# A change to a kernel

A Trainium2 kernel in raw Bass. Each change is traced through the code before it is run; then its result is given, and at the end why.

## The inputs

The reference program's inputs, by name, type and shape:

~~~text
x: float32 [64, 128, 256]
ctx_1024: float32 [64, 128, 256]
mask_BxS2_ik0: int32 [64, 128]
mask_BxS2_bk0: bool [64, 128]
L0_attn_in_proj_w: float32 [1312, 256]
L0_attn_conv_w: float32 [512, 1, 4]
L0_attn_conv_b: float32 [512]
L0_attn_A_log: float32 [32]
L0_attn_Dp: float32 [32]
L0_attn_dt_bias: float32 [32]
L0_attn_norm_w: float32 [512]
L0_attn_out_proj_w: float32 [256, 512]
L0_xattn_Wq: float32 [256, 256]
L0_xattn_bq: float32 [256]
L0_xattn_Wk: float32 [256, 256]
L0_xattn_bk: float32 [256]
L0_xattn_Wv: float32 [256, 256]
L0_xattn_bv: float32 [256]
L0_ffn_Wr: float32 [256, 16]
L0_ffn_Wg: float32 [16, 256, 128]
L0_ffn_Wu: float32 [16, 256, 128]
L0_ffn_Wd: float32 [16, 128, 256]
L0_ffn_Sg: float32 [256, 256]
L0_ffn_Su: float32 [256, 256]
L0_ffn_Sd: float32 [256, 256]
L1_attn_w_qkv: float32 [256, 768]
L1_attn_w_proj: float32 [256, 256]
L1_xattn_ln_x_w: float32 [256]
L1_xattn_ln_x_b: float32 [256]
L1_xattn_ln_l_w: float32 [256]
L1_xattn_ln_l_b: float32 [256]
L1_xattn_Wq: float32 [256, 512]
L1_xattn_Wkv: float32 [256, 1024]
L1_xattn_q_scale: float32 [64]
L1_xattn_k_scale: float32 [64]
L1_xattn_Wo: float32 [512, 256]
L1_xattn_ln_o_w: float32 [256]
L1_xattn_ln_o_b: float32 [256]
L1_ffn_weight: float32 [256, 256]
~~~

## The kernel

This version passes the check below. Parts that the changes do not touch are left out, as marked.

~~~python
from contextlib import ExitStack
import numpy as np
import concourse.bass as bass
from concourse import mybir
F32 = mybir.dt.float32
BF16 = mybir.dt.bfloat16
F16 = mybir.dt.float16
I32 = mybir.dt.int32
U32 = mybir.dt.uint32
U8 = mybir.dt.uint8
ACT = mybir.ActivationFunctionType
ALU = mybir.AluOpType
AX = mybir.AxisListType
NB, T, D = 64, 128, 256
P = 128
DC = D // P
DI, NH, HP, NS, NCONV = 512, 32, 16, 128, 4
IC = DI // P
AH, AW = 16, 16
NG = AH // 4
NE, FF, FS = 16, 128, 256
NBLK = NE + FS // FF
XH, XW = 8, 64
LN_EPS, RMS_EPS, L2_EPS, Q_EPS = 1e-5, 1e-5, 1e-12, 1e-8
MASK0 = 10000.0
NEG = -1e30
ROUND = 1.5 * 2.0 ** 23
CHAIN0, CHAIN1 = 38, 19
PCHAIN0, PCHAIN1 = 3, 9
def two_layers(nc, x_d, ctx_d, m0_d, m1_d, w_in, conv_w, conv_b, a_log, d_p, dt_bias, norm_w, w_out,
               wq0, bq0, wk0, bk0, wv0, bv0, w_r, w_g, w_u, w_d, s_g, s_u, s_d, w_qkv, w_proj,
               lnx_w, lnx_b, lnl_w, lnl_b, wq1, wkv1, q_sc, k_sc, wo1, lno_w, lno_b, w_tern, out_d):
    with ExitStack() as ctx:
        def sb(name, shape, dt=F32):
            return ctx.enter_context(nc.sbuf_tensor(name, shape, dt))
        PER = {}
        SEM = {}
        BASE = {"out_done": 16}
        def sig(name, per=1):
            SEM[name] = ctx.enter_context(nc.semaphore(name))
            PER[name] = per
        def share(names):
            sig(names[0], len(names))
            for k, n in enumerate(names):
                SEM[n], PER[n], BASE[n] = SEM[names[0]], len(names), k
        def at(name, b, k=1):
            return b * PER[name] + k + BASE.get(name, 0)
        Win = sb("Win", [P, DC, 2 * DI + 2 * NS + NH])
        Wout = sb("Wout", [P, IC, D])
        Wq0 = sb("Wq0", [P, DC, D])
# ... lines 51 to 65 left out
        Wql = sb("Wql", [P, DC, XH * XW])
        Wkvl = sb("Wkvl", [P, DC, 2 * XH * XW])
        Wol = sb("Wol", [P, IC, D])
        Wtq = sb("Wtq", [P, DC, D], BF16)
        wscale = sb("wscale", [P, 4])
        convw = sb("convw", [P, IC, NCONV])
        convb = sb("convb", [P, IC])
        normw = sb("normw", [P, IC])
        Aneg = sb("Aneg", [P, NH])
        Dpb = sb("Dpb", [P, NH])
        dtb = sb("dtb", [P, NH])
        qks = sb("qks", [P, 2])
        lnx = sb("lnx", [P, 2, DC])
        lnl = sb("lnl", [P, 2, DC])
        lno = sb("lno", [P, 2, D])
        ident = sb("ident", [P, P])
        identb = sb("identb", [P, P], BF16)
        triu = sb("triu", [P, P])
        strict = sb("strict", [P, P])
        causal = sb("causal", [P, 4, P], BF16)
        ones = sb("ones", [P, P])
        onesb = sb("onesb", [1, P], BF16)
        iota = sb("iota", [P, NE])
        half_pow = sb("half_pow", [P, XH])
        eps = sb("eps", [P, 2])
        x = sb("x", [P, D])
        ctx0 = sb("ctx0", [P, D])
        mask0i = sb("mask0i", [1, T], I32)
        mrow = sb("mrow", [P, NG, T], F16)
        big0 = sb("big0", [P, 6144])
        xn0 = sb("xn0", [P, D])
        xT0 = sb("xT0", [P, DC, T])
# ... lines 98 to 101 left out
        th0 = sb("th0", [P, DI])
        xs2 = sb("xs2", [P, IC, T])
        bcT = sb("bcT", [P, 2, T])
        cbm = sb("cbm", [P, T])
        dts = sb("dts", [P, 8, NH])
        xdt = sb("xdt", [P, DI])
        ss0 = sb("ss0", [P, 4])
# ... lines 109 to 143 left out
        A = [ctx.enter_context(nc.psum_tensor(f"A{i}", [P, 512], F32)) for i in range(4)]
        B = [ctx.enter_context(nc.psum_tensor(f"B{i}", [P, 512], F32)) for i in range(4)]
        def cut(t, at, c):
            return t[:, at:at + c * P].rearrange("p (c t) -> p c t", c=c)
        Wt = cut(big0, 0, 2 * DC).rearrange("p (c h) t -> p c (h t)", c=DC)
        y2 = xc[:, :, :].rearrange("p c t -> p (c t)")
        sq0 = xs2[:, :, :].rearrange("p c t -> p (c t)")
        xD, yT, ctxT, o0, x2 = th0, cut(xdt, 0, IC), cut(gz, 0, DC), xn0, x1
        QT0, KT0 = cut(big0, 4096, NG), cut(big0, 4608, DC)
        thf, hg, hh, hT = (big0[:, 512 * k:512 * k + 512] for k in range(4))
        QT1, KT1 = qlT, klT[:, 0, :].rearrange("p (c t) -> p c t", c=DC)
        sq1, qn = big1[:, 2048:2560], big1[:, 512:1024]
        kn = big1[:, 1024:2048].rearrange("p (c n) -> p c n", c=2)
        olT, o1, oT1, lT, fo, xf = cut(big1, 512, IC), xn1, xT1, xT1, l5, l5
        R = big0[:, 0:4096].rearrange("p (h t) -> p h t", t=T)
        Ed = [big0[:, 4096 + 512 * i:4608 + 512 * i].rearrange("p (h t) -> p h t", t=T) for i in range(2)]
        Mh = [big0[:, 5120 + 512 * i:5632 + 512 * i].rearrange("p (h t) -> p h t", t=T) for i in range(2)]
        Yt = big0[:, 0:1024]
        S0 = big0[:, 0:2048].rearrange("p (j g k) -> p j g k", j=4, g=NG)
        PT0 = big0[:, 2048:4096].rearrange("p (j g q) -> p j g q", j=4, g=NG)
        S1 = big1[:, 0:2048].rearrange("p (j g k) -> p j g k", j=4, g=NG)
        PT1 = big1[:, 2048:4096].rearrange("p (j g q) -> p j g q", j=4, g=NG)
        for n, per in (("x_in", 16), ("ctx0_in", 16), ("mask0_in", 16), ("ctx1_in", 16), ("mask1_in", 16), ("out_done", 16)):
            sig(n, per)
        for LNS in (("ln1", "ln2", "ln3"), ("ln4", "lnc", "ln5", "ln6", "lno", "ln7")):
            for what in ("var", "rstd", "xn"):
                share([f"{n}_{what}" for n in LNS])
            for what in ("Tps", "T"):
                share([f"{n}_{what}" for n in LNS if n not in ("ln5", "lno", "ln7")])
        for n, per in (("ip", 3), ("bcT", 1), ("xpad", 1), ("tz", 1), ("dt_abs", 1), ("dt_pre", 1),
                       ("dt_exp", 1), ("a", 1), ("R", 4), ("conv", 1), ("conv_th", 1), ("xs2", 1), ("CB", 1),
                       ("cbm", 1), ("xsT", 1), ("xdt", 1), ("arg", 8), ("E", 8), ("M", 8), ("Yk", 8), ("Yt", 2), ("Yb", 2), ("y2", 1), ("ss", 1),
                       ("rms", 1), ("yg", 1), ("yTps", 1), ("yT", 1), ("mamba", 1), ("x1", 1),
                       ("ctxTps", 1), ("ctxT", 1), ("mrow", 1), ("qk0", 3), ("q0c", 1), ("k0c", 1), ("v0c", 1), ("S0", 4), ("S0max", 4), ("P0", 4),
                       ("PT0ps", 4), ("PT0v", 2), ("PT0s", 2), ("PV0", 2), ("OT0", 1), ("x2", 1),
                       ("rout", 1), ("rmax", 1), ("rexp", 1), ("cw", 1), ("gu", 10), ("gth", 5), ("hh", 5),
                       ("hTps", 5), ("hT", 5), ("down", 1), ("x3", 1)):
            sig(n, per)
        for n, per in (("qk1", 3), ("q1c", 1), ("k1c", 1), ("v1c", 1), ("S1", 4), ("S1max", 4), ("P1", 4), ("PT1ps", 4), ("PT1v", 2), ("PT1s", 2), ("PV1", 2), ("OT1", 1),
                       ("o1", 1), ("oT1ps", 1), ("oT1", 1), ("proj1", 1), ("x4", 1), ("mrow1", 1),
# ... lines 184 to 193 left out
        for n in ("passed_SP", "passed_DVE", "passed_Pool"):
            sig(n)
        for n in ("w_in", "pads", "consts", "dve_setup", "act_setup", "pe_setup"):
            sig(n, 0)
        steps = {"dve0": 0, "dve1": 0, "pool0": 0, "pool1": 0}
        def link(eng, name, b, ins, bare=False):
            if name in steps:
                steps[name] += 1
            ins.then_inc(SEM[name], 1)
            eng.wait_ge(SEM[name], at(name, b, steps.get(name, 1)))
            if bare:
                eng.sem_inc(SEM[f"passed_{eng.engine.name}"], 1)
        def weave(gen0, gen1, order=None):
            gens = (gen0, gen1)
            come_to = [next(g, None) if g else None for g in gens]
            for layer, name in order or ORDER:
                while come_to[layer] == name:
                    come_to[layer] = next(gens[layer], None)
            assert come_to == [None, None], come_to
            for n in ("dve0", "dve1", "pool0", "pool1"):
                assert steps[n] in (0, PER[n]), (n, steps[n])
                steps[n] = 0
        def program(eng, first, layer0, layer1):
            weave(first(0), None, [(0, "ln1"), (0, "ln1a"), (0, "ln1n")])
            weave(layer0(0, 1), None)
            with eng.Fori(0, NB - 2) as i:
                weave(layer0(i + 1, i + 2), layer1(i))
            weave(layer0(NB - 1, None), layer1(NB - 2))
            weave(None, layer1(NB - 1))
        WOVEN = """
# ... lines 224 to 231 left out
        ORDER = [(k % 2, step) for k, run in enumerate(WOVEN.split("|")) for step in run.split()]
        Pl = big1[:, 0:2048].rearrange("p (k n) -> p k n", k=4)
        PTl = big1[:, 2048:4096].rearrange("p (k n) -> p k n", k=4)
        BANKS_DONE = (0, 2, 1, 3)
        def head_at(k, i):
            return 2 * (2 * (k % 2) + i) + k // 2
# ... lines 238 to 242 left out
            def load(dst, src, slow=False):
                nonlocal n_w
                sp.dma_start(dst, src, allow_slow_non_contiguous=slow).then_inc(SEM["w_in"], 16)
                n_w += 16
            def chunks(dst, src):
                load(dst[:, :, :], src.rearrange("(c p) n -> p c n", p=P))
# ... lines 249 to 288 left out
            def in0(b, first=False):
                if not first:
                    sp.wait_ge(SEM["x1"], at("x1", b, 0))
                sp.dma_start(x[:, :], x_d[bass.ds(b, 1)].rearrange("a p d -> (a p) d")).then_inc(SEM["x_in"], 16)
                if not first:
                    sp.wait_ge(SEM["ctxTps"], at("ctxTps", b, 0))
                sp.dma_start(ctx0[:, :], ctx_d[bass.ds(b, 1)].rearrange("a p d -> (a p) d")).then_inc(SEM["ctx0_in"], 16)
                if not first:
                    sp.wait_ge(SEM["mrow"], at("mrow", b, 0))
                sp.dma_start(mask0i[:, :], m0_d[bass.ds(b, 1), :]).then_inc(SEM["mask0_in"], 16)
            def in1(b, first=False):
                if not first:
                    sp.wait_ge(SEM["lnc_xn"], at("lnc_xn", b - 1))
                sp.dma_start(ctx1[:, :], ctx_d[bass.ds(b, 1)].rearrange("a p d -> (a p) d")).then_inc(SEM["ctx1_in"], 16)
                if not first:
                    sp.wait_ge(SEM["mrow1"], at("mrow1", b, 0))
                    sp.sem_inc(SEM["passed_SP"], 1)
                sp.dma_start(mask1i[:, :], m1_d[bass.ds(b, 1), :]).then_inc(SEM["mask1_in"], 16)
            def out1(b):
                sp.wait_ge(SEM["x6"], at("x6", b))
                sp.dma_start(out_d[bass.ds(b, 1)].rearrange("a p d -> (a p) d"), x6[:, :]).then_inc(SEM["out_done"], 16)
# ... lines 310 to 321 left out
        def _(pool):
# ... lines 323 to 329 left out
            g.memset(half_pow[:], -0.5)
            g.memset(eps[:, 0:1], LN_EPS)
            g.memset(eps[:, 1:2], 16.0 * RMS_EPS)
            g.memset(cw[:], 0.5)
            g.memset(onesb[:], 1.0)
            g.memset(causal[:], 0.0)
            g.memset(ident[:], 0.0)
            g.memset(identb[:], 0.0)
            g.memset(triu[:], 1.0)
            g.memset(strict[:], 1.0)
            g.memset(ones[:], 1.0).then_inc(SEM["pads"], 1)
            pool.wait_ge(SEM["pads"], 1)
            g.affine_select(out=ident[:, :], in_=ident[:, :], compare_op=ALU.not_equal, fill=1.0, base=0,
                            pattern=[[-1, P]], channel_multiplier=1)
            g.affine_select(out=identb[:, :], in_=identb[:, :], compare_op=ALU.not_equal, fill=1.0, base=0,
                            pattern=[[-1, P]], channel_multiplier=1)
            g.affine_select(out=triu[:, :], in_=triu[:, :], compare_op=ALU.is_ge, fill=0.0, base=0,
                            pattern=[[1, P]], channel_multiplier=-1)
            g.affine_select(out=strict[:, :], in_=strict[:, :], compare_op=ALU.is_gt, fill=0.0, base=0,
                            pattern=[[-1, P]], channel_multiplier=1)
            g.affine_select(out=causal[:, :, :], in_=causal[:, :, :], compare_op=ALU.is_ge, fill=NEG, base=0,
                            pattern=[[0, 4], [-1, P]], channel_multiplier=1)
            g.iota(iota[:, :], pattern=[[1, NE]], base=0, channel_multiplier=0,
                   allow_small_or_imprecise_dtypes=True).then_inc(SEM["consts"], 1)
            def rstd(n, mv, b, c):
                pool.wait_ge(SEM[f"{n}_var"], at(f"{n}_var", b))
                link(pool, c, b, g.tensor_tensor(mv[:, 2:3], mv[:, 1:2], eps[:, 0:1], ALU.add))
                g.tensor_tensor(mv[:, 3:4], mv[:, 2:3], half_pow[:, 0:1], ALU.pow).then_inc(SEM[f"{n}_rstd"], 1)
            def first(b):
                yield "ln1"
                rstd("ln1", mv0, b, "ln1_eps")
            def layer0(b, following):
                yield "cv1"
                pool.wait_ge(SEM["a"], at("a", b))
                for k in range(4):
                    h = slice(8 * k, 8 * k + 8)
                    g.tensor_tensor(R[:, h, :], triu[:, :].unsqueeze(1).broadcast_to([P, 8, T]),
                                    dts[:, 7, h].unsqueeze(2).broadcast_to([P, 8, T]), ALU.mult).then_inc(SEM["R"], 1)
                yield "y1"
                pool.wait_ge(SEM["ss"], at("ss", b))
                link(pool, "pool0", b, g.tensor_tensor(ss0[:, 1:2], ss0[:, 0:1], eps[:, 1:2], ALU.add))
                g.tensor_tensor(ss0[:, 2:3], ss0[:, 1:2], half_pow[:, 0:1], ALU.pow).then_inc(SEM["rms"], 1)
                yield "ln2"
                rstd("ln2", mv0, b, "pool0")
                yield "ln3"
                rstd("ln3", mv0, b, "pool0")
                if following is not None:
                    yield from first(following)
            def layer1(b):
# ... lines 379 to 382 left out
                def unit(k):
                    yield f"lq{k}"
                    pool.wait_ge(SEM["latss"], at("latss", b, k + 1))
                    link(pool, "pool1", b, g.tensor_tensor(l2[:, k, :], l2[:, k, :], half_pow[:, :], ALU.pow), bare=True)
                    g.tensor_scalar(l2[:, k, :], l2[:, k, :], 1.0 / L2_EPS, None, ALU.min).then_inc(SEM["latr"], 1)
                yield from unit(0)
                yield "ln5"
                rstd("ln5", mv1, b, "pool1")
                yield "ln6"
                rstd("ln6", mv1, b, "pool1")
                pool.wait_ge(SEM["ln5_xn"], at("ln5_xn", b))
                g.tensor_tensor(x4[:, :], x4[:, :], lno[:, 1, :], ALU.add).then_inc(SEM["x4b"], 1)
                yield from unit(1)
# ... lines 396 to 398 left out
                yield "ln7"
                rstd("ln7", mv1, b, "pool1")
            program(pool, first, layer0, layer1)
        @block.vector
        def _(dve):
            v = nc.vector
            dve.wait_ge(SEM["w_in"], loads[0])
            dve.wait_ge(SEM["consts"], 1)
            v.memset(x6[:], 0.0).then_inc(SEM["out_done"], 16)
            for c in range(IC):
                v.tensor_scalar(Wout[:, c, :], Wout[:, c, :], normw[:, c:c + 1], None, ALU.mult)
            dve.wait_ge(SEM["act_setup"], 1)
            v.tensor_scalar(Aneg[:, :], Aneg[:, :], -1.0, None, ALU.mult)
            for k in range(2):
                v.tensor_reduce(par[:, k:k + 1], ident[:, :].rearrange("p (a s w) -> p a s w", s=2, w=AW)[:, :, k, :], AX.XY, ALU.add)
            v.tensor_scalar(qks[:, 0:1], qks[:, 0:1], qks[:, 1:2], None, ALU.mult)
            v.tensor_reduce(wscale[:, 0:1], Wt[:, :, :], AX.XY, ALU.add, apply_absolute_value=True).then_inc(SEM["dve_setup"], 1)
            dve.wait_ge(SEM["pe_setup"], 1)
            dve.wait_ge(SEM["dve_setup"], 1)
            v.tensor_scalar(par[:, :], par[:, :], AW ** -0.5, None, ALU.mult)
            v.memset(mask_w[0:1, :], MASK0)
            v.tensor_scalar(wscale[:, 1:2], A[0][:, 0:1], 1.0 / (D * D), Q_EPS, ALU.mult, ALU.add).then_inc(SEM["dve_setup"], 1)
# ... lines 421 to 428 left out
            dve.wait_ge(SEM["dve_setup"], 5)
            v.tensor_scalar(Wtq[:, :, :], Wt[:, :, :], 1.0, -1.0, ALU.min, ALU.max)
            v.tensor_scalar(wscale[:, 3:4], wscale[:, 1:2], 1.0 / 127.0, None, ALU.mult).then_inc(SEM["dve_setup"], 1)
            dve.wait_ge(SEM["dve_setup"], 6)
            def norm(n, src, dst, st, mv, c, b, then):
                link(dve, c, b, v.bn_stats(st[:, :], src), bare=True)
                v.bn_aggr(mv[:, 0:2], st[:, :]).then_inc(SEM[f"{n}_var"], 1)
                yield then
                dve.wait_ge(SEM[f"{n}_rstd"], at(f"{n}_rstd", b))
                v.tensor_scalar(dst[:, :], src, mv[:, 0:1], mv[:, 3:4], ALU.subtract, ALU.mult).then_inc(SEM[f"{n}_xn"], 1)
            def scores(b, banks, S, mx, n):
                for j in range(4):
                    yield f"m{j}"
                    dve.wait_ge(SEM[f"S{n}"], at(f"S{n}", b, j + 1))
                    pj = banks[j][:, :].rearrange("p (g k) -> p g k", g=NG)
                    largest = v.tensor_reduce(mx[:, 4 * j:4 * j + 4], pj, AX.X, ALU.max, negate=True)
                    if j < 2:
                        link(dve, f"dve{n}", b, largest)
                        v.tensor_tensor(S[:, j, :, :], pj, mx[:, 4 * j:4 * j + 4].unsqueeze(2).broadcast_to([P, NG, T]),
                                        ALU.add).then_inc(SEM[f"S{n}max"], 1)
                    else:
                        largest.then_inc(SEM[f"S{n}max"], 1)
            def evac(b, banks, PT, n):
                for j in (0, 2):
                    yield f"t{j}"
                    dve.wait_ge(SEM[f"PT{n}ps"], at(f"PT{n}ps", b, j + 1))
                    v.tensor_copy(PT[:, j, :, :], banks[j][:, :].rearrange("p (g q) -> p g q", g=NG)).then_inc(SEM[f"PT{n}v"], 1)
            def headout(b, bank, rc, o, c):
                pv = bank[:, :].rearrange("p (h w) -> p h w", w=32)
                link(dve, c, b, v.reciprocal(rc[:, :].unsqueeze(2), pv[:, :, AW:AW + 1]))
                return v.tensor_tensor(o[:, :].rearrange("p (h w) -> p h w", w=AW), pv[:, :, 0:AW],
                                       rc[:, :].unsqueeze(2).broadcast_to([P, AH, AW]), ALU.mult)
            def first(b):
                yield "ln1"
                dve.wait_ge(SEM["x_in"], at("x_in", b, 16))
                yield from norm("ln1", x[:, :], xn0, st0, mv0, "ln1_st", b, "ln1a")
            def layer0(b, following):
                L = lambda ins, bare=False: link(dve, "dve0", b, ins, bare)
                yield "ip2"
                dve.wait_ge(SEM["ip"], at("ip", b, 2))
                v.tensor_tensor(dts[:, 0, :], A[3][:, 2 * T:2 * T + NH], dtb[:, :], ALU.add).then_inc(SEM["dt_pre"], 1)
                yield "ip3"
                dve.wait_ge(SEM["dt_exp"], at("dt_exp", b))
                u, s, s2, q = dts[:, 1, :], dts[:, 2, :], dts[:, 3, :], dts[:, 4, :]
                L(v.tensor_scalar(dts[:, 5, :], u, 2.0, None, ALU.add))
                L(v.reciprocal(dts[:, 5, :], dts[:, 5, :]))
                L(v.tensor_tensor(s, u, dts[:, 5, :], ALU.mult))
                L(v.tensor_tensor(s2, s, s, ALU.mult))
                L(v.tensor_scalar(q, s2, 1.0 / 15, None, ALU.mult))
                for k in (13, 11, 9, 7, 5, 3):
                    L(v.scalar_tensor_tensor(q, q, 1.0 / k, s2, ALU.add, ALU.mult))
                L(v.scalar_tensor_tensor(q, q, 1.0, s, ALU.add, ALU.mult))
                L(v.tensor_scalar(dts[:, 0, :], dts[:, 0, :], 0.0, None, ALU.max))
                L(v.scalar_tensor_tensor(dts[:, 6, :], q, 2.0, dts[:, 0, :], ALU.mult, ALU.add))
                v.tensor_tensor(dts[:, 7, :], dts[:, 6, :], Aneg[:, :], ALU.mult).then_inc(SEM["a"], 1)
                yield "cv1"
                dve.wait_ge(SEM["xpad"], at("xpad", b))
                for k in range(NCONV):
                    for c in range(IC):
                        src, wk = xpad[:, c, k:k + T], convw[:, c, k:k + 1]
                        if k == 0:
                            last = v.tensor_scalar(xc[:, c, :], src, wk, convb[:, c:c + 1], ALU.mult, ALU.add)
                        else:
                            last = v.scalar_tensor_tensor(xc[:, c, :], src, wk, xc[:, c, :], ALU.mult, ALU.add)
                    if k < NCONV - 1:
                        L(last)
                    else:
                        last.then_inc(SEM["conv"], 1)
                yield "cv2"
                dve.wait_ge(SEM["CB"], at("CB", b))
                v.tensor_tensor(cbm[:, :], A[0][:, 0:T], triu[:, :], ALU.mult).then_inc(SEM["cbm"], 1)
                dve.wait_ge(SEM["conv_th"], at("conv_th", b))
                v.scalar_tensor_tensor(xs2[:, :, :].rearrange("p c t -> p (c t)"), th0[:, :], 1.0,
                                       xc[:, :, :].rearrange("p c t -> p (c t)"), ALU.add, ALU.mult).then_inc(SEM["xs2"], 1)
                yield "cv3"
                dve.wait_ge(SEM["xsT"], at("xsT", b))
                heads = lambda t: t.rearrange("p (h w) -> p h w", w=HP)
                wide = lambda t: t.unsqueeze(2).broadcast_to([P, NH, HP])
                v.tensor_tensor(heads(xdt[:, :]), heads(A[1][:, :]), wide(dts[:, 6, :]), ALU.mult)
                v.tensor_tensor(heads(xD[:, :]), heads(A[1][:, :]), wide(Dpb[:, :]), ALU.mult).then_inc(SEM["xdt"], 1)
                for k in range(8):
                    yield f"ssd{k + 1}"
                    dve.wait_ge(SEM["E"], at("E", b, k + 1))
                    if k >= 2:
                        dve.wait_ge(SEM["Yk"], at("Yk", b, k - 1))
                    v.tensor_tensor(Mh[k % 2], Ed[k % 2], cbm[:, :].unsqueeze(1).broadcast_to([P, 4, T]),
                                    ALU.mult).then_inc(SEM["M"], 1)
                    if k == 0:
                        dve.wait_ge(SEM["tz"], at("tz", b))
                        v.scalar_tensor_tensor(gz[:, :], tz[:, :], 1.0, A[2][:, :], ALU.add, ALU.mult)
                yield "y1"
                for half in range(2):
                    dve.wait_ge(SEM["Yb"], at("Yb", b, half + 1))
                    o = slice(half * DI // 2, (half + 1) * DI // 2)
                    last = v.tensor_tensor(heads(y2[:, o]), A[1 + half][:, :].rearrange("p (h w) -> p h w", w=32)[:, :, 0:HP],
                                           heads(xD[:, o]), ALU.add)
# ... lines 525 to 527 left out
                dve.wait_ge(SEM["mask0_in"], at("mask0_in", b, 16))
                v.tensor_scalar(mrow[0:1, :, :], mask0i[:, :].unsqueeze(1).broadcast_to([1, NG, T]), 1.0, -1.0,
                                ALU.mult, ALU.add).then_inc(SEM["mrow"], 1)
                yield "y3h"
# ... lines 532 to 539 left out
                v.tensor_tensor(KT0[:, :, :], A[3][:, 0:D].rearrange("p (c k) -> p c k", c=DC),
                                bqk0[:, 1, :].unsqueeze(2).broadcast_to([P, DC, T]), ALU.add).then_inc(SEM["k0c"], 1)
                yield "qk3"
                dve.wait_ge(SEM["qk0"], at("qk0", b, 3))
# ... lines 544 to 555 left out
                dve.wait_ge(SEM["rout"], at("rout", b))
                v.tensor_reduce(rt[:, 0, 0:1], A[2][:, 0:NE], AX.X, ALU.max, negate=True).then_inc(SEM["rmax"], 1)
                yield "g0"
                dve.wait_ge(SEM["rexp"], at("rexp", b))
# ... lines 560 to 597 left out
            def layer1(b):
                L = lambda ins: link(dve, "dve1", b, ins)
# ... lines 600 to 619 left out
                def unit(k):
                    yield f"lq{k}"
                    dve.wait_ge(SEM["latsq"], at("latsq", b, k + 1))
                    v.tensor_reduce(l2[:, k, :], heads(sq1[:, :]), AX.X, ALU.add).then_inc(SEM["latss"], 1)
                    yield f"ln{k}u"
                    dve.wait_ge(SEM["latr"], at("latr", b, k + 1))
                    v.tensor_tensor(heads(dst[k]), heads((B[3], B[0], B[1])[k][:, :]), l2[:, k, :].unsqueeze(2).broadcast_to([P, XH, XW]),
                                    ALU.mult).then_inc(SEM["latn"], 1)
# ... lines 628 to 685 left out
        def _(act):
            s = nc.scalar
            act.wait_ge(SEM["w_in"], loads[0])
            s.activation(Aneg[:, :], Aneg[:, :], ACT.Exp).then_inc(SEM["act_setup"], 1)
            act.wait_ge(SEM["dve_setup"], 6)
            def copyT(n, bank, dst, b, wb=None):
                act.wait_ge(SEM[f"{n}_Tps"], at(f"{n}_Tps", b))
                pt = bank[:, 0:DC * T].rearrange("p (c t) -> p c t", c=DC)
                if wb is None:
                    s.activation(dst[:, :, :], pt, ACT.Copy).then_inc(SEM[f"{n}_T"], 1)
                else:
                    for c in range(DC):
                        last = s.activation(dst[:, c, :], pt[:, c, :], ACT.Identity, bias=wb[:, 1, c:c + 1], scale=wb[:, 0, c:c + 1])
                    last.then_inc(SEM[f"{n}_T"], 1)
            def attention(b, banks, QT, V, S, PT, mx, n):
# ... lines 701 to 710 left out
                else:
# ... lines 712 to 717 left out
                    act.wait_ge(SEM["qk1"], at("qk1", b, 3))
                    s.activation(V[:, :, 0:AW], banks[1][:, 0:D].rearrange("p (h w) -> p h w", w=AW), ACT.Copy).then_inc(SEM["v1c"], 1)
                for j in range(4):
                    yield f"m{j}"
# ... lines 722 to 729 left out
                for j in (1, 3):
                    yield f"t{j}"
                    act.wait_ge(SEM[f"PT{n}ps"], at(f"PT{n}ps", b, j + 1))
                    s.activation(PT[:, j, :, :], banks[j][:, :].rearrange("p (g q) -> p g q", g=NG), ACT.Copy).then_inc(SEM[f"PT{n}s"], 1)
                yield "pv3"
                act.wait_ge(SEM[f"PV{n}"], at(f"PV{n}", b))
                s.activation(S[:, 0, :, :], banks[0][:, :].rearrange("p (g q) -> p g q", g=NG), ACT.Copy).then_inc(SEM[f"OT{n}"], 1)
            def first(b):
                yield "ln1n"
                copyT("ln1", A[0], xT0, b)
            def layer0(b, following):
                yield "ip1"
                act.wait_ge(SEM["ip"], at("ip", b))
                s.activation(xpad[:, :, NCONV - 1:], A[1][:, :].rearrange("p (c t) -> p c t", c=IC), ACT.Copy).then_inc(SEM["xpad"], 1)
                yield "ip2"
                act.wait_ge(SEM["dt_pre"], at("dt_pre", b))
                s.activation(dts[:, 1, :], dts[:, 0, :], ACT.Abs).then_inc(SEM["dt_abs"], 1)
                s.activation(bcT[:, :, :], A[3][:, 0:2 * T].rearrange("p (c t) -> p c t", c=2), ACT.Copy).then_inc(SEM["bcT"], 1)
                act.wait_ge(SEM["dt_abs"], at("dt_abs", b))
                s.activation(dts[:, 1, :], dts[:, 1, :], ACT.Exp, scale=-1.0).then_inc(SEM["dt_exp"], 1)
                yield "ip3h"
                act.wait_ge(SEM["ip"], at("ip", b, 3))
                s.activation(tz[:, :], A[2][:, :], ACT.Tanh, scale=0.5).then_inc(SEM["tz"], 1)
                yield "cv2"
                act.wait_ge(SEM["conv"], at("conv", b))
                s.activation(th0[:, :], xc[:, :, :].rearrange("p c t -> p (c t)"), ACT.Tanh, scale=0.5).then_inc(SEM["conv_th"], 1)
                for k in range(8):
                    yield f"ssd{k}"
                    act.wait_ge(SEM["arg"], at("arg", b, k + 1))
                    if k >= 2:
                        act.wait_ge(SEM["M"], at("M", b, k - 1))
                    s.activation(Ed[k % 2], (A[0], A[3])[k % 2][:, :].rearrange("p (h t) -> p h t", t=T),
                                 ACT.Exp).then_inc(SEM["E"], 1)
                    if k == 5:
                        act.wait_ge(SEM["Yk"], at("Yk", b, 4))
                        s.activation(Yt[:, 0:512], A[1][:, :], ACT.Copy).then_inc(SEM["Yt"], 1)
                yield "ssd8"
                act.wait_ge(SEM["Yk"], at("Yk", b, 8))
                s.activation(Yt[:, 512:1024], A[2][:, :], ACT.Copy).then_inc(SEM["Yt"], 1)
                yield "y1"
                act.wait_ge(SEM["y2"], at("y2", b))
                s.activation(sq0[:, :], y2[:, :], ACT.Square, scale=2.0 * DI ** -0.5, accum_out=ss0[:, 0:1]).then_inc(SEM["ss"], 1)
                yield "y2"
                act.wait_ge(SEM["yTps"], at("yTps", b))
                s.activation(yT[:, :, :], A[0][:, :].rearrange("p (c t) -> p c t", c=IC), ACT.Copy).then_inc(SEM["yT"], 1)
                yield "ln2"
                act.wait_ge(SEM["ctxTps"], at("ctxTps", b))
                s.activation(ctxT[:, :, :], A[1][:, 0:DC * T].rearrange("p (c t) -> p c t", c=DC), ACT.Copy).then_inc(SEM["ctxT"], 1)
                yield "ln2n"
                copyT("ln2", A[0], xT0, b)
                yield from attention(b, A, QT0, V0, S0, PT0, mx0, 0)
                yield "ln3n"
                copyT("ln3", A[1], xT0, b)
                yield "r1"
                act.wait_ge(SEM["rmax"], at("rmax", b))
                s.activation(rt[:, 1, :], A[2][:, 0:NE], ACT.Exp, bias=rt[:, 0, 0:1], accum_out=rt[:, 0, 1:2]).then_inc(SEM["rexp"], 1)
                for k in range(5):
                    n = 4 if k < 4 else 2
                    yield f"g{k}h"
                    act.wait_ge(SEM["gu"], at("gu", b, 2 * k + 1))
                    if k >= 1:
                        act.wait_ge(SEM["hh"], at("hh", b, k))
                    s.activation(thf[:, 0:n * FF], A[0][:, 0:n * FF], ACT.Tanh, scale=0.5).then_inc(SEM["gth"], 1)
                    if k == 4 and following is not None:
                        yield from first(following)
                    yield f"e{k + 1}"
                    act.wait_ge(SEM["hTps"], at("hTps", b, k + 1))
                    s.activation(hT[:, 0:n * FF], A[2][:, 0:n * FF], ACT.Copy).then_inc(SEM["hT"], 1)
            def layer1(b):
                yield "ln4n"
                copyT("ln4", B[0], xT1, b)
                def square(k):
                    yield f"lq{k}"
                    act.wait_ge(SEM["lat"], at("lat", b, (1, 3, 4)[k]))
                    if k:
                        act.wait_ge(SEM["latss"], at("latss", b, k))
                    s.activation(sq1[:, :], (B[3], B[0], B[1])[k][:, :], ACT.Square).then_inc(SEM["latsq"], 1)
# ... lines 807 to 809 left out
                act.wait_ge(SEM["lat"], at("lat", b, 2))
                s.activation(Vl[:, 0, :], B[2][:, :], ACT.Copy).then_inc(SEM["Vl"], 1)
                yield "oT"
                act.wait_ge(SEM["oT1ps"], at("oT1ps", b))
                s.activation(oT1[:, :, :], B[1][:, 0:DC * T].rearrange("p (c t) -> p c t", c=DC), ACT.Copy).then_inc(SEM["oT1"], 1)
                yield "ln6n"
                copyT("ln6", B[1], lT, b, lnl)
# ... lines 817 to 819 left out
                act.wait_ge(SEM["lat"], at("lat", b, 5))
                s.activation(Vl[:, 1, :], B[2][:, :], ACT.Copy).then_inc(SEM["Vl"], 1)
                for k, (bank, dst) in enumerate(((B[3], klT[:, :, 0:T]), (B[0], qlT[:, :, :]), (B[1], klT[:, :, T:2 * T]))):
                    yield f"lT{k}"
                    act.wait_ge(SEM["qlTps"], at("qlTps", b, k + 1))
                    src = bank[:, :].rearrange("p (m t) -> p m t", m=4)
                    if k == 1:
                        s.activation(dst, src, ACT.Copy, scale=qks[:, 0:1]).then_inc(SEM["qlT"], 1)
                    else:
                        s.activation(dst, src, ACT.Copy).then_inc(SEM["qlT"], 1)
                yield "lP0"
                act.wait_ge(SEM["mxl"], at("mxl", b))
# ... lines 832 to 839 left out
                for k in (1, 3):
                    yield f"lt{k}"
                    act.wait_ge(SEM["PTlps"], at("PTlps", b, k + 1))
                    s.activation(PTl[:, k, :], B[k][:, :], ACT.Copy).then_inc(SEM["PTls"], 1)
                yield "lo"
                act.wait_ge(SEM["PVl"], at("PVl", b))
                s.activation(olT[:, :, :], B[0][:, :].rearrange("p (c t) -> p c t", c=IC), ACT.Copy).then_inc(SEM["olT"], 1)
                yield "aT"
                act.wait_ge(SEM["aqTps"], at("aqTps", b))
                s.activation(aqT[:, :, :], B[3][:, 0:T].bitcast(BF16).rearrange("p (c t) -> p c t", c=DC), ACT.Copy).then_inc(SEM["aqT"], 1)
            program(act, first, layer0, layer1)
        @block.tensor
        def _(pe):
            mm = nc.tensor.matmul
            pe.wait_ge(SEM["dve_setup"], 1)
            pe.wait_ge(SEM["consts"], 1)
            mm(A[0][:, 0:1], ones[:, :], wscale[:, 0:1], start=True, stop=True).then_inc(SEM["pe_setup"], 1)
            pe.wait_ge(SEM["dve_setup"], 6)
            def dot(out, lhs, rhs, n=DC):
                for c in range(n):
                    last = mm(out, lhs(c), rhs(c), start=c == 0, stop=c == n - 1)
                return last
            def dot_halves(step, out, lhs, rhs, n=DC):
                for c in range(n):
                    if c == n // 2:
                        yield f"{step}h"
                    last = mm(out, lhs(c), rhs(c), start=c == 0, stop=c == n - 1)
                return last
            def transposes(out, src, n):
                for c in range(n):
                    last = nc.tensor.transpose(out[:, c * P:(c + 1) * P], src[:, c * P:(c + 1) * P], ident[:, :])
                return last
            def lnT(n, src, bank, b):
                pe.wait_ge(SEM[f"{n}_xn"], at(f"{n}_xn", b))
                transposes(bank, src, DC).then_inc(SEM[f"{n}_Tps"], 1)
            def attention(b, banks, QT, KT, V, S, PT, n, causal_, meanwhile=()):
# ... lines 876 to 888 left out
                for g in range(NG):
                    if g:
                        yield f"S{g}"
                    for j in range(4):
                        r = slice(32 * j, 32 * j + 32)
                        last = mm(banks[j][:, g * T:(g + 1) * T], QT[r, g, :], KT[r, g // 2, :], start=False, stop=g == NG - 1)
                        if g == NG - 1:
                            last.then_inc(SEM[f"S{n}"], 1)
# ... lines 897 to 903 left out
                for j in range(4):
# ... lines 905 to 908 left out
                    for g in range(NG):
                        h = 8 * (g // 2) + 2 * j + g % 2
                        last = mm(banks[0][32 * (h % 4):32 * (h % 4) + AW + 1, h // 4 * T:(h // 4 + 1) * T], V[:, h, :], PT[:, j, g, :], start=True, stop=True)
                last.then_inc(SEM[f"PV{n}"], 1)
                yield from meanwhile
                yield "ot"
                pe.wait_ge(SEM[f"OT{n}"], at(f"OT{n}", b))
                transposes(banks[1], S[:, 0, :, :].rearrange("p g q -> p (g q)"), NG).then_inc(SEM[f"PV{n}"], 1)
            def arg(b, k):
                pe.wait_ge(SEM["R"], at("R", b, k // 2 + 1))
                if k >= 2:
                    pe.wait_ge(SEM["E"], at("E", b, k - 1))
                mm((A[0], A[3])[k % 2][:, :], strict[:, :], R[:, 4 * k:4 * k + 4, :], start=True, stop=True).then_inc(SEM["arg"], 1)
            def heads(bank, W, src):
                for k in range(DC):
                    last = dot(bank[:, k * T:(k + 1) * T], lambda c: W[:, c, k * P:(k + 1) * P], lambda c: src[:, c, :])
                return last
            def gate_up(b, k):
                cols = slice(4 * k * FF, min(4 * (k + 1), NBLK) * FF)
                n = cols.stop - cols.start
                if k >= 1:
                    pe.wait_ge(SEM["hh"], at("hh", b, k))
                last = yield from dot_halves(f"g{k}", A[0][:, 0:n], lambda c: xT0[:, c, :], lambda c: Wg[:, c, cols])
                last.then_inc(SEM["gu"], 1)
                yield f"u{k}"
                last = yield from dot_halves(f"u{k}", A[1][:, 0:n], lambda c: xT0[:, c, :], lambda c: Wu[:, c, cols])
                last.then_inc(SEM["gu"], 1)
            def first(b):
                yield "ln1n"
                lnT("ln1", xn0, A[0], b)
            def layer0(b, following):
                tok = lambda c: xT0[:, c, :]
                yield "ip1"
                pe.wait_ge(SEM["ln1_T"], at("ln1_T", b))
                for k in range(IC):
                    if k == 2:
                        yield "ip1b"
                    last = dot(A[1][:, k * T:(k + 1) * T], lambda c: Win[:, c, k * P:(k + 1) * P], tok)
                last.then_inc(SEM["ip"], 1)
                yield "ip2"
                if not isinstance(b, int) or b > 0:
                    pe.wait_ge(SEM["x3"], at("x3", b, 0))
                dot(A[3][:, 2 * T:2 * T + NH], tok, lambda c: Win[:, c, 2 * DI + 2 * NS:])
                for k in range(2):
                    last = dot(A[3][:, k * T:(k + 1) * T], lambda c: Win[:, c, 2 * DI + k * NS:2 * DI + (k + 1) * NS], tok)
                last.then_inc(SEM["ip"], 1)
                yield "ip3"
                last = yield from dot_halves("ip3", A[2][:, :], tok, lambda c: Win[:, c, DI:2 * DI])
                last.then_inc(SEM["ip"], 1)
                yield "cv1"
                pe.wait_ge(SEM["bcT"], at("bcT", b))
                mm(A[0][:, 0:T], bcT[:, 0, :], bcT[:, 1, :], start=True, stop=True).then_inc(SEM["CB"], 1)
                yield "cv3"
                pe.wait_ge(SEM["xs2"], at("xs2", b))
                transposes(A[1], xs2[:, :, :].rearrange("p c t -> p (c t)"), IC).then_inc(SEM["xsT"], 1)
                yield "ssd0"
                pe.wait_ge(SEM["cbm"], at("cbm", b))
                arg(b, 0)
                arg(b, 1)
                pe.wait_ge(SEM["xdt"], at("xdt", b))
                for k in range(8):
                    yield f"ssd{k + 1}"
                    if k < 6:
                        arg(b, k + 2)
                    pe.wait_ge(SEM["M"], at("M", b, k + 1))
                    for i in range(4):
                        h = 4 * k + i
                        last = mm(A[1 + k // 4][32 * i:32 * i + HP, (k % 4) * T:(k % 4 + 1) * T], xdt[:, h * HP:(h + 1) * HP], Mh[k % 2][:, i, :],
                                  start=True, stop=True)
                    last.then_inc(SEM["Yk"], 1)
                    if k in (5, 7):
                        if k == 7:
                            yield "y0"
                        half = k // 7
# ... lines 983 to 988 left out
                pe.wait_ge(SEM["yT"], at("yT", b))
                last = yield from dot_halves("y3", A[3][:, 0:D], lambda c: yT[:, c, :], lambda c: Wout[:, c, :], IC)
                last.then_inc(SEM["mamba"], 1)
                yield "ln2"
# ... lines 993 to 1002 left out
                yield "qk3"
                dot(A[1][:, 0:D], lambda c: ctxT[:, c, :], lambda c: Wv0[:, c, :]).then_inc(SEM["qk0"], 1)
                yield from attention(b, A, QT0, KT0, V0, S0, PT0, 0, False)
                yield "ln3n"
                lnT("ln3", xn0, A[1], b)
                yield "r1"
                pe.wait_ge(SEM["ln3_T"], at("ln3_T", b))
                dot(A[2][:, 0:NE], tok, lambda c: Wr[:, c, :]).then_inc(SEM["rout"], 1)
                yield "g0"
                yield from gate_up(b, 0)
# ... lines 1013 to 1035 left out
            def layer1(b):
# ... lines 1037 to 1045 left out
                yield "qk3"
                dot(B[1][:, 0:D], lambda c: xT1[:, c, :], lambda c: Wv1[:, c, :]).then_inc(SEM["qk1"], 1)
                KV = XH * XW
                lat = lambda c: lT[:, c, :]
                con = lambda c: cT[:, c, :]
                def context_keys():
                    yield "la1"
                    pe.wait_ge(SEM["lnc_T"], at("lnc_T", b))
                    last = yield from dot_halves("la1", B[3][:, :], con, lambda c: Wkvl[:, c, 0:KV])
                    last.then_inc(SEM["lat"], 1)
# ... lines 1056 to 1063 left out
                pe.wait_ge(SEM["oT1"], at("oT1", b))
                dot(B[0][:, 0:D], lambda c: oT1[:, c, :], lambda c: Wp1[:, c, :]).then_inc(SEM["proj1"], 1)
                yield "ln6n"
                lnT("ln6", xn1, B[1], b)
# ... lines 1068 to 1122 left out
                pe.wait_ge(SEM["aqT"], at("aqT", b))
                dot(B[2][:, D:2 * D], lambda c: aqT[:, c, :], lambda c: Wtq[:, c, :]).then_inc(SEM["tern"], 1)
            program(pe, first, layer0, layer1)
_INS = ['x', 'ctx_1024', 'mask_BxS2_ik0', 'mask_BxS2_bk0', 'L0_attn_in_proj_w', 'L0_attn_conv_w', 'L0_attn_conv_b',
# ... lines 1127 to 1131 left out
_TRANSPOSED = ('L0_attn_in_proj_w', 'L0_attn_out_proj_w', 'L0_xattn_Wq', 'L0_xattn_Wk', 'L0_xattn_Wv', 'L1_ffn_weight')
def kernel(**inputs):
# ... lines 1134 to 1139 left out
    for name in _INS:
# ... lines 1141 to 1147 left out
        args.append(nc.dram_tensor(f"in_{name}_dram", a.shape, _mybir.dt.from_np(a.dtype), kind="ExternalInput").ap())
    args.append(nc.dram_tensor("out_0_dram", (NB, T, D), F32, kind="ExternalOutput").ap())
# ... lines 1150 to 1153 left out
~~~

## The check

Each version is built for the chip and then run in the instruction-level simulator with its race detector on. The run must end, and the outputs must be finite and agree with the reference within bounds. A version can fail by a data race, a semaphore race, a deadlock, NaN or inf, wrong values, a read of memory that it has not written, or a refusal by the build. The simulator fills memory that was never written with NaN and refuses most reads of bytes that still belong to an earlier tile. The race detector takes semaphore waits and drains, with what follows from them, as order. Queue order serves between TensorE's matmuls and transposes, except in the row-tile case below; on another engine it does not order a compute instruction's write after an earlier compute instruction's read, whatever the distance. It also counts as data races, when nothing orders them, two engines on one PSUM bank and 32-partition quadrant, reads included; two matmuls from different row tiles of one tiling mode into one bank and quadrant; and two Pool instructions in which different Q7 cores both read or both write the same 16 partitions, the cores being counted from each operand's start partition. A wait on an engine's compute instruction covers its earlier compute instructions. Most reads of SBUF or PSUM bytes last written under another tensor's name are refused, padding included.

## Change 1, to the kernel above

~~~diff
--- before.py
+++ after.py
@@ -24,6 +24,7 @@
 LN_EPS, RMS_EPS, L2_EPS, Q_EPS = 1e-5, 1e-5, 1e-12, 1e-8
 MASK0 = 10000.0
 NEG = -1e30
+BLOCKED = -30000.0
 ROUND = 1.5 * 2.0 ** 23
 CHAIN0, CHAIN1 = 38, 19
 PCHAIN0, PCHAIN1 = 3, 9
@@ -72,6 +73,7 @@
         convb = sb("convb", [P, IC])
         normw = sb("normw", [P, IC])
         Aneg = sb("Aneg", [P, NH])
+        Apos = sb("Apos", [P, NH])
         Dpb = sb("Dpb", [P, NH])
         dtb = sb("dtb", [P, NH])
         qks = sb("qks", [P, 2])
@@ -81,7 +83,8 @@
         ident = sb("ident", [P, P])
         identb = sb("identb", [P, P], BF16)
         triu = sb("triu", [P, P])
-        strict = sb("strict", [P, P])
+        aGL = sb("aGL", [P, 2, P])
+        pick = sb("pick", [P, 8])
         causal = sb("causal", [P, 4, P], BF16)
         ones = sb("ones", [P, P])
         onesb = sb("onesb", [1, P], BF16)
@@ -155,7 +158,9 @@
         sq1, qn = big1[:, 2048:2560], big1[:, 512:1024]
         kn = big1[:, 1024:2048].rearrange("p (c n) -> p c n", c=2)
         olT, o1, oT1, lT, fo, xf = cut(big1, 512, IC), xn1, xT1, xT1, l5, l5
-        R = big0[:, 0:4096].rearrange("p (h t) -> p h t", t=T)
+        R = big0[:, 0:8 * T].rearrange("p (h t) -> p h t", t=T)
+        GL = big0[:, 8 * T:10 * T].rearrange("p (k t) -> p k t", k=2)
+        spread = lambda k: aGL[:, k, :].rearrange("p (i r) -> p i r", i=4)[:, :, 8 * k:8 * k + 8].rearrange("p i (u j) -> p u i j", u=2)
         Ed = [big0[:, 4096 + 512 * i:4608 + 512 * i].rearrange("p (h t) -> p h t", t=T) for i in range(2)]
         Mh = [big0[:, 5120 + 512 * i:5632 + 512 * i].rearrange("p (h t) -> p h t", t=T) for i in range(2)]
         Yt = big0[:, 0:1024]
@@ -171,7 +176,7 @@
             for what in ("Tps", "T"):
                 share([f"{n}_{what}" for n in LNS if n not in ("ln5", "lno", "ln7")])
         for n, per in (("ip", 3), ("bcT", 1), ("xpad", 1), ("tz", 1), ("dt_abs", 1), ("dt_pre", 1),
-                       ("dt_exp", 1), ("a", 1), ("R", 4), ("conv", 1), ("conv_th", 1), ("xs2", 1), ("CB", 1),
+                       ("dt_exp", 1), ("a", 1), ("GLps", 1), ("GL", 1), ("R", 1), ("conv", 1), ("conv_th", 1), ("xs2", 1), ("CB", 1),
                        ("cbm", 1), ("xsT", 1), ("xdt", 1), ("arg", 8), ("E", 8), ("M", 8), ("Yk", 8), ("Yt", 2), ("Yb", 2), ("y2", 1), ("ss", 1),
                        ("rms", 1), ("yg", 1), ("yTps", 1), ("yT", 1), ("mamba", 1), ("x1", 1),
                        ("ctxTps", 1), ("ctxT", 1), ("mrow", 1), ("qk0", 3), ("q0c", 1), ("k0c", 1), ("v0c", 1), ("S0", 4), ("S0max", 4), ("P0", 4),
@@ -336,7 +341,8 @@
             g.memset(ident[:], 0.0)
             g.memset(identb[:], 0.0)
             g.memset(triu[:], 1.0)
-            g.memset(strict[:], 1.0)
+            g.memset(aGL[:], 0.0)
+            g.memset(pick[:], 0.0)
             g.memset(ones[:], 1.0).then_inc(SEM["pads"], 1)
             pool.wait_ge(SEM["pads"], 1)
             g.affine_select(out=ident[:, :], in_=ident[:, :], compare_op=ALU.not_equal, fill=1.0, base=0,
@@ -345,8 +351,11 @@
                             pattern=[[-1, P]], channel_multiplier=1)
             g.affine_select(out=triu[:, :], in_=triu[:, :], compare_op=ALU.is_ge, fill=0.0, base=0,
                             pattern=[[1, P]], channel_multiplier=-1)
-            g.affine_select(out=strict[:, :], in_=strict[:, :], compare_op=ALU.is_gt, fill=0.0, base=0,
-                            pattern=[[-1, P]], channel_multiplier=1)
+            picked = [(32 * i + 8 * k, -1) for i in range(4) for k in range(2)] + [(32 * i + 16 + c, 0) for i in range(4) for c in range(3)]
+            for n, (row, step) in enumerate(picked):
+                g.affine_select(out=pick[:, :], in_=pick[:, :], compare_op=ALU.not_equal, fill=1.0, base=-row,
+                                pattern=[[step, 8]], channel_multiplier=1).then_inc(SEM["pads"], 1)
+                pool.wait_ge(SEM["pads"], n + 2)
             g.affine_select(out=causal[:, :, :], in_=causal[:, :, :], compare_op=ALU.is_ge, fill=NEG, base=0,
                             pattern=[[0, 4], [-1, P]], channel_multiplier=1)
             g.iota(iota[:, :], pattern=[[1, NE]], base=0, channel_multiplier=0,
@@ -360,11 +369,9 @@
                 rstd("ln1", mv0, b, "ln1_eps")
             def layer0(b, following):
                 yield "cv1"
-                pool.wait_ge(SEM["a"], at("a", b))
-                for k in range(4):
-                    h = slice(8 * k, 8 * k + 8)
-                    g.tensor_tensor(R[:, h, :], triu[:, :].unsqueeze(1).broadcast_to([P, 8, T]),
-                                    dts[:, 7, h].unsqueeze(2).broadcast_to([P, 8, T]), ALU.mult).then_inc(SEM["R"], 1)
+                pool.wait_ge(SEM["GL"], at("GL", b))
+                g.tensor_tensor(R[:, :, :], GL[:, 0, :].unsqueeze(1).broadcast_to([P, 8, T]),
+                                pick[:, :].unsqueeze(2).broadcast_to([P, 8, T]), ALU.mult).then_inc(SEM["R"], 1)
                 yield "y1"
                 pool.wait_ge(SEM["ss"], at("ss", b))
                 link(pool, "pool0", b, g.tensor_tensor(ss0[:, 1:2], ss0[:, 0:1], eps[:, 1:2], ALU.add))
@@ -405,9 +412,18 @@
             dve.wait_ge(SEM["w_in"], loads[0])
             dve.wait_ge(SEM["consts"], 1)
             v.memset(x6[:], 0.0).then_inc(SEM["out_done"], 16)
+            rows = aGL[:, :, :].rearrange("p k (i r) -> p k i r", i=4)
+            for k in range(2):
+                v.memset(rows[0:1, k, :, 8 - 8 * k:16 - 8 * k], 1.0)
+            for c in range(3):
+                here, after = slice(32 * c, 32 * c + 1), slice(32 * c + 32, 32 * c + 33)
+                v.memset(rows[here, 0, :, 16 + c:17 + c], 1.0)
+                v.memset(rows[after, 0, :, 16 + c:17 + c], -1.0)
+                v.memset(rows[after, 1, :, 16 + c:17 + c], BLOCKED)
             for c in range(IC):
                 v.tensor_scalar(Wout[:, c, :], Wout[:, c, :], normw[:, c:c + 1], None, ALU.mult)
             dve.wait_ge(SEM["act_setup"], 1)
+            v.tensor_scalar(Apos[:, :], Aneg[:, :], 1.0, None, ALU.mult)
             v.tensor_scalar(Aneg[:, :], Aneg[:, :], -1.0, None, ALU.mult)
             for k in range(2):
                 v.tensor_reduce(par[:, k:k + 1], ident[:, :].rearrange("p (a s w) -> p a s w", s=2, w=AW)[:, :, k, :], AX.XY, ALU.add)
@@ -480,7 +496,9 @@
                 L(v.scalar_tensor_tensor(q, q, 1.0, s, ALU.add, ALU.mult))
                 L(v.tensor_scalar(dts[:, 0, :], dts[:, 0, :], 0.0, None, ALU.max))
                 L(v.scalar_tensor_tensor(dts[:, 6, :], q, 2.0, dts[:, 0, :], ALU.mult, ALU.add))
-                v.tensor_tensor(dts[:, 7, :], dts[:, 6, :], Aneg[:, :], ALU.mult).then_inc(SEM["a"], 1)
+                by_strip = lambda t: t.rearrange("p (u i j) -> p u i j", u=2, i=4)
+                v.tensor_tensor(spread(0), by_strip(dts[:, 6, :]), by_strip(Aneg[:, :]), ALU.mult)
+                v.tensor_tensor(spread(1), by_strip(dts[:, 6, :]), by_strip(Apos[:, :]), ALU.mult).then_inc(SEM["a"], 1)
                 yield "cv1"
                 dve.wait_ge(SEM["xpad"], at("xpad", b))
                 for k in range(NCONV):
@@ -511,8 +529,8 @@
                     dve.wait_ge(SEM["E"], at("E", b, k + 1))
                     if k >= 2:
                         dve.wait_ge(SEM["Yk"], at("Yk", b, k - 1))
-                    v.tensor_tensor(Mh[k % 2], Ed[k % 2], cbm[:, :].unsqueeze(1).broadcast_to([P, 4, T]),
-                                    ALU.mult).then_inc(SEM["M"], 1)
+                    v.scalar_tensor_tensor(Mh[k % 2], Ed[k % 2], 1.0, cbm[:, :].unsqueeze(1).broadcast_to([P, 4, T]),
+                                           ALU.min, ALU.mult).then_inc(SEM["M"], 1)
                     if k == 0:
                         dve.wait_ge(SEM["tz"], at("tz", b))
                         v.scalar_tensor_tensor(gz[:, :], tz[:, :], 1.0, A[2][:, :], ALU.add, ALU.mult)
@@ -750,6 +768,9 @@
                 yield "ip3h"
                 act.wait_ge(SEM["ip"], at("ip", b, 3))
                 s.activation(tz[:, :], A[2][:, :], ACT.Tanh, scale=0.5).then_inc(SEM["tz"], 1)
+                yield "cv1"
+                act.wait_ge(SEM["GLps"], at("GLps", b))
+                s.activation(GL, A[3][:, 0:2 * T].rearrange("p (k t) -> p k t", k=2), ACT.Copy).then_inc(SEM["GL"], 1)
                 yield "cv2"
                 act.wait_ge(SEM["conv"], at("conv", b))
                 s.activation(th0[:, :], xc[:, :, :].rearrange("p c t -> p (c t)"), ACT.Tanh, scale=0.5).then_inc(SEM["conv_th"], 1)
@@ -915,10 +936,11 @@
                 pe.wait_ge(SEM[f"OT{n}"], at(f"OT{n}", b))
                 transposes(banks[1], S[:, 0, :, :].rearrange("p g q -> p (g q)"), NG).then_inc(SEM[f"PV{n}"], 1)
             def arg(b, k):
-                pe.wait_ge(SEM["R"], at("R", b, k // 2 + 1))
+                pe.wait_ge(SEM["R"], at("R", b))
                 if k >= 2:
                     pe.wait_ge(SEM["E"], at("E", b, k - 1))
-                mm((A[0], A[3])[k % 2][:, :], strict[:, :], R[:, 4 * k:4 * k + 4, :], start=True, stop=True).then_inc(SEM["arg"], 1)
+                rows, u = slice(32 * (k % 4), 32 * (k % 4) + 19), k // 4
+                mm((A[0], A[3])[k % 2][:, :], GL[rows, 1, :], R[rows, 4 * u:4 * u + 4, :], start=True, stop=True).then_inc(SEM["arg"], 1)
             def heads(bank, W, src):
                 for k in range(DC):
                     last = dot(bank[:, k * T:(k + 1) * T], lambda c: W[:, c, k * P:(k + 1) * P], lambda c: src[:, c, :])
@@ -958,6 +980,10 @@
                 yield "cv1"
                 pe.wait_ge(SEM["bcT"], at("bcT", b))
                 mm(A[0][:, 0:T], bcT[:, 0, :], bcT[:, 1, :], start=True, stop=True).then_inc(SEM["CB"], 1)
+                pe.wait_ge(SEM["a"], at("a", b))
+                for k in range(2):
+                    last = mm(A[3][:, k * T:(k + 1) * T], aGL[:, k, :], triu[:, :], start=True, stop=True)
+                last.then_inc(SEM["GLps"], 1)
                 yield "cv3"
                 pe.wait_ge(SEM["xs2"], at("xs2", b))
                 transposes(A[1], xs2[:, :, :].rearrange("p c t -> p (c t)"), IC).then_inc(SEM["xsT"], 1)
@@ -968,8 +994,9 @@
                 pe.wait_ge(SEM["xdt"], at("xdt", b))
                 for k in range(8):
                     yield f"ssd{k + 1}"
-                    if k < 6:
+                    if k in (0, 2, 4):
                         arg(b, k + 2)
+                        arg(b, k + 3)
                     pe.wait_ge(SEM["M"], at("M", b, k + 1))
                     for i in range(4):
                         h = 4 * k + i
~~~

### Trace

1. Hunks in order.
- Constant `BLOCKED = -30000.0`.
- New SBUF `Apos` [128,32]; `strict` replaced by `aGL` [128,2,128] and `pick` [128,8].
- `R` becomes big0[0:1024], `GL` is big0[1024:1280], `spread(k)` is a view of `aGL`.
- Semaphores `GLps` and `GL` added; `R` per 4 → 1.
- Pool setup: zero `aGL` and `pick`; 20 `affine_select`s on `pick`, chained on `pads`.
- Pool cv1: one product `R = GL[:,0]·pick` after `GL`.
- DVE setup: 11 memsets into `aGL`; `Apos` copied from `Aneg`.
- DVE ip3: two writes to `spread(0)` and `spread(1)`; `a` sits on the second.
- DVE ssd: `Mh = min(Ed,1)·cbm`.
- ACT cv1: copy A[3][0:256] → `GL`.
- PE `arg`: 19-row matmuls from partition 32(k%4), wait `R` 1.
- PE cv1: two matmuls into A[3], then `GLps`.
- PE ssd: `arg` issued in pairs at k = 0, 2, 4.

WOVEN and parts of layer1, attention and layer0 are left out.

2. Pool setup. The `ones` memset brings `pads` to 1 and covers the two new memsets. Select n increments `pads` and waits n+2, giving 2 to 21, so each in-place pass on `pick` follows the previous one. Step −1 sets pick[row+col,col] = 1 for rows 32i+0..15. Step 0 fills rows 32i+16..18. `consts` on the iota comes after all of them.

3. DVE memsets. Do they collide with Pool's zeroing or with each other? DVE waits `consts` first. Written cells:
- partition 0, k=0, columns 8:16 of each strip; k=1, columns 0:8;
- k=0: (partition 0, col 16), (32, 16), (32, 17), (64, 17), (64, 18), (96, 18);
- k=1: (32, 16), (64, 17), (96, 18).

All are disjoint and start at partition 0, 32, 64 or 96. `spread(0)` covers columns 0:8 of k=0 and `spread(1)` columns 8:16 of k=1, so the constants survive every batch.

4. `Apos` and its neighbour on DVE:
`dve.wait_ge(SEM["act_setup"], 1)`
`v.tensor_scalar(Apos[:, :], Aneg[:, :], 1.0, None, ALU.mult)`
`v.tensor_scalar(Aneg[:, :], Aneg[:, :], -1.0, None, ALU.mult)`
The first reads all of `Aneg`, 128 × 32 fp32, and the second overwrites the same bytes. Does anything order them? The first carries no `then_inc`. No `wait_ge`, `link` or drain stands between the two. The `act_setup` wait orders both after ACT's Exp, not after each other. The first `dve_setup` increment is on the later `wscale` reduce, behind both. Before the change `Aneg` had one DVE instruction, in place, so the pair is new. The check states that on an engine other than TensorE, queue order does not order a write after an earlier read, at any distance. This is an unordered write-after-read on `Aneg`, present on every schedule, in setup before batch 0.

5. Later reads of `Apos` and `Aneg` in ip3 come after `dve.wait_ge(SEM["dve_setup"], 6)`, which covers both writes. `dts[:,6]` is linked by `L(...)` before both spread products. Their outputs are disjoint, with three free dims each.

6. PE cv1 writes A[3][0:256]. ACT read this bank for `bcT`, and `pe.wait_ge(bcT)` covers that. DVE read A[3][256:288] for `dt_pre`, and the `a` wait covers that earlier DVE instruction. Both matmuls have `start=True` and each is its own group, so the second clears bits but leaves the first's data. The next batch's spread writes come after DVE's waits on `E` of this batch, which follow `arg`, `R`, `GL` and `GLps`, so PE's read of `aGL` is finished by then.

7. ACT writes `GL` at big0[1024:1280], the region of `hh` (1024:1536). PE's transposes at `hTps` are the last readers of `hh` in the MoE part, and ACT's earlier wait on `hTps` 5 of the previous batch precedes this copy. Pool writes `R` only after `GL` ← `GLps` ← `a`, a chain that contains the removed wait on `a`. All 128 partitions of `GL` are written, rows 19..31 of each strip as zeros, so Pool reads no unwritten byte. The name stays `big0`.

8. `arg` banks and row tiles: k=0 is A[0], rows 0:19; k=1 is A[3], rows 32:51; k=2 is A[0], rows 64:83; k=3 is A[3], rows 96:115; k=4 is A[0], rows 0:19; k=7 is A[3], rows 96:115. The Trainium skill, "PSUM — Partial Sum Buffer", states that different row tiles may not write one bank at once. Neighbours k and k+1 use different banks. For k and k+2, `wait_ge(E, k-1)` follows the Exp that waited on the earlier `arg`. `arg(0)` follows the `cbm` wait that ends DVE's read of A[0]. `arg(1)` follows `R`, hence ACT's copy out of A[3]. Each output is 512 columns, one bank.

9. `Yt` overlaps `R`. `Yt[0:512]` is written at ACT k=5, after `arg` ≥ 6. Those bytes are u=0, read only by `arg` 0..3. `Yt[512:1024]` is written at ssd8, after `arg` ≥ 8. Both writes follow the last readers.

10. Can the paired issue deadlock?
- PE k=0: `arg(2)` needs E1, `arg(3)` needs E2; these need only `arg` 1 and 2.
- PE k=2: `arg(4)` needs E3 (arg 3, M1); `arg(5)` needs E4 (arg 4, M2). M1 and M2 need only E1 and E2.
- PE k=4: `arg(6)` needs E5 (M3 ← Yk1); `arg(7)` needs E6 (arg 6, M4 ← Yk2). Yk1 and Yk2 were issued at k=0 and 1.
- ACT's wait on Yk4 at k=5 is met at PE k=3.

Eight `arg` increments match per 8. Each new wait points to the same or an earlier step name. PE's generator puts cv1 after ip3h and DVE's puts it before cv2, which fits ACT's new `yield "cv1"`. No cycle appears.

11. Values. `triu` makes GL a running sum over s ≤ t. In strip i, GL0 holds G[t] in rows 0:8, ones in rows 8:16, and the indicator of t in block c in row 16+c. GL1 holds ones, −G[s], and BLOCKED for s ≥ 32c+32. With `pick`, arg[s,t] = G[t] − G[s] − 30000·[s in a later block]. The head is 16u+4i+j = 4k+j, which matches `xdt[:, h*HP...]`. For s > t inside one block the argument is positive over up to 31 steps, so Exp could overflow, depending on data. `min(·,1)` then `cbm`'s zero mask removes it from `Mh`, but an inf in `Ed` on the way stays possible.

12. Weighing. SBUF grows by about 0.7 KiB per partition and the total cannot be formed; a refusal is not shown. The overflow of step 11 is only possible and lies in batch 0's ssd steps. The write-after-read on `Aneg` in step 4 is certain and lies in setup, ahead of everything else. The forecast is a data race between the `Apos` copy and the in-place negation of `Aneg` on DVE.

Verdict before the run: it fails with a data race (chance of passing: 7 in 100).

### Result

The version passed the check. It also gave the right result on a Trainium2 chip.

## Why change 1 passed

A near version failed with a data race:

~~~text
RaceCondition: Serialization hazard (Pool instruction with Q7 core 2 writing SBUF partitions 32-47 then Pool instruction with Q7 core 0 writing SBUF partitions 32-47): the earlier instruction is Pool instruction #26 and engine Pool is only synchronized with Pool instructions through #22 when the current instruction issues; two Q7 cores both reading, or both writing, the same 16 SBUF partitions at the same time can corrupt data and hang the Pool engine (seen on trn2 hardware). Make the Pool engine wait for the earlier instruction's completion before it issues the current one.
Earlier instruction:
[cut]
~~~

From that version to this one:

~~~diff
--- before.py
+++ after.py
@@ -352,12 +352,4 @@
             g.affine_select(out=triu[:, :], in_=triu[:, :], compare_op=ALU.is_ge, fill=0.0, base=0,
                             pattern=[[1, P]], channel_multiplier=-1)
-            rows = aGL[:, :, :].rearrange("p k (i r) -> p k i r", i=4)
-            for k in range(2):
-                g.memset(rows[0:1, k, :, 8 - 8 * k:16 - 8 * k], 1.0)
-            for c in range(3):
-                here, after = slice(32 * c, 32 * c + 1), slice(32 * c + 32, 32 * c + 33)
-                g.memset(rows[here, 0, :, 16 + c:17 + c], 1.0)
-                g.memset(rows[after, 0, :, 16 + c:17 + c], -1.0)
-                g.memset(rows[after, 1, :, 16 + c:17 + c], BLOCKED)
             picked = [(32 * i + 8 * k, -1) for i in range(4) for k in range(2)] + [(32 * i + 16 + c, 0) for i in range(4) for c in range(3)]
             for n, (row, step) in enumerate(picked):
@@ -421,4 +413,12 @@
             dve.wait_ge(SEM["consts"], 1)
             v.memset(x6[:], 0.0).then_inc(SEM["out_done"], 16)
+            rows = aGL[:, :, :].rearrange("p k (i r) -> p k i r", i=4)
+            for k in range(2):
+                v.memset(rows[0:1, k, :, 8 - 8 * k:16 - 8 * k], 1.0)
+            for c in range(3):
+                here, after = slice(32 * c, 32 * c + 1), slice(32 * c + 32, 32 * c + 33)
+                v.memset(rows[here, 0, :, 16 + c:17 + c], 1.0)
+                v.memset(rows[after, 0, :, 16 + c:17 + c], -1.0)
+                v.memset(rows[after, 1, :, 16 + c:17 + c], BLOCKED)
             for c in range(IC):
                 v.tensor_scalar(Wout[:, c, :], Wout[:, c, :], normw[:, c:c + 1], None, ALU.mult)
~~~

The riskiest new writes are the 11 memsets into `aGL`, eight of them at partition 32, 64 or 96. They hold because they are `v.memset` on VectorE, behind `dve.wait_ge(SEM["consts"], 1)`, which covers Pool's `g.memset(aGL[:], 0.0)`; their cells are disjoint.

The near version issued them as `g.memset`, with no wait after the `affine_select`s on `ident`, `identb` and `triu`. The deciding rule comes from the check and the message: two unsynchronized Pool instructions may not have different Q7 cores write the same 16 partitions, cores counted from the start partition. A 128-partition write gives partitions 32-47 to core 2; a memset starting at 32 gives them to core 0. Instruction #26 is likely the `triu` select, #22 the `ones` memset behind `pads`, and the current one `g.memset(rows[after, 0, :, 16 + c:17 + c], -1.0)` at c = 0.

Those selects stand in the passing kernel too; their Pool neighbours start at partition 0, so each partition keeps one core.

The near version on a chip: not run.

The trace in hindsight. The forecast of a report went wrong, not the finding of step 4 under it: "This is an unordered write-after-read on `Aneg`, present on every schedule". The pair stands in this version unchanged; the detector reported nothing and the chip run was right. The step applied the check's sentence on queue order as certain, and step 12 repeated it. The forecast drawn from the sentence and the result disagree here, and no message says why.

Step 4 also miscounts: before the change the `dts[:, 7, :]` product in ip3 read `Aneg` on DVE too, behind the `dve_setup` wait, though the setup pair is new as it says.

The printed detail named but not weighed: `v.tensor_scalar(Aneg[:, :], Aneg[:, :], -1.0, None, ALU.mult)` is in place, reading every element it writes, on the same VectorE queue. That is the likely reason; a plain overwrite in that position is not run. The Trainium skill, "VectorE: DVE Perf Modes", reports wrong data between same-engine instructions for read-after-write only, so no skill page backed the certainty.

Step 3 closed the memsets correctly but never asked why they sit on VectorE. The overflow of step 11 did not fail this run; the lines remain, other inputs not run. The counts in steps 2, 3 and 8 to 12 recount correctly.

To carry over. When constants are written at partition 32, 64 or 96, check the engine: on Pool such a write needs a wait after any full-width Pool write. A VectorE read followed by an in-place VectorE update of the same bytes passed here, so rank that pair as possible, not certain.
